# A change to a kernel

A Trainium2 kernel in Tile for eight cores. Each change is traced through the code before it is run; then its result is given, and at the end why.

## The inputs

From the reference program:

~~~python
kernel_name = 'mk_conv_seq_d2_conv_nchw512_r2_c874f6'
~~~

The reference program's inputs, by name, type and shape, before any split over the cores:

~~~text
x: bfloat16 [4, 256, 32, 32]
L0_conv_gn_w: bfloat16 [256]
L0_conv_gn_b: bfloat16 [256]
L0_conv_wq: bfloat16 [256, 256]
L0_conv_bq: bfloat16 [256]
L0_conv_wk: bfloat16 [256, 256]
L0_conv_bk: bfloat16 [256]
L0_conv_wv: bfloat16 [256, 256]
L0_conv_bv: bfloat16 [256]
L0_conv_wo: bfloat16 [256, 256]
L0_conv_bo: bfloat16 [256]
L1_conv_wb: bfloat16 [32, 256]
L1_conv_bb: bfloat16 [32]
L1_conv_wc: bfloat16 [32, 256]
L1_conv_bc: bfloat16 [32]
L1_conv_wd: bfloat16 [256, 256]
L1_conv_bd: bfloat16 [256]
L1_conv_alpha: bfloat16 [1]
L1_conv_beta: bfloat16 [1]
~~~

## The kernel

This version passes the check below.

~~~python
import numpy as np
import ml_dtypes
import concourse.tile as tile
from concourse import bass, mybir
from concourse.libnrt import PhysicalAddress, get_dma_mask_from_physical, logical_to_physical_core_id
BF = mybir.dt.bfloat16
F32 = mybir.dt.float32
AF = mybir.ActivationFunctionType
ALU = mybir.AluOpType
AX = mybir.AxisListType
ET = mybir.EngineType
EPS = 1e-5
def input_shard_spec():
    return {"x": (("core_a", "core_b"), None, None, None)}
def _phys(arm, rank):
    base = arm.logical - arm.logical % 8
    p = logical_to_physical_core_id(base + rank, arm.node_id_4, trn_type="TRN2")
    return PhysicalAddress.from_phys(p, node_id=arm.node_id_4), p
def kernel(tc, ins, outs):
    nc = tc.nc
    PE, ACT, DVE, POOL, SP = nc.tensor, nc.scalar, nc.vector, nc.gpsimd, nc.sync
    cst_np = np.concatenate(
        [np.eye(128), np.kron(np.eye(16), np.ones((8, 8))) / 8.0], axis=1
    ).astype(ml_dtypes.bfloat16)
    cst_d = nc.inline_tensor(cst_np, name="cst_c")
    with (
        tc.sbuf_pool(name="w", bufs=1) as wp,
        tc.sbuf_pool(name="work", bufs=2) as kp,
        tc.psum_pool(name="ps", bufs=2) as pp,
        tc.manual_schedule(engines={ET.PE, ET.Activation, ET.DVE, ET.SP, ET.Pool}),
    ):
        body(tc, nc, ins, outs[0], cst_d, wp, kp, pp, PE, ACT, DVE, POOL, SP)
def body(tc, nc, ins, out, cst_d, wp, kp, pp, PE, ACT, DVE, POOL, SP):
    def W(shape, dt, name):
        return wp.tile(list(shape), dt, name=name)
    def psT(shape=(128, 1024), dt=BF):
        return pp.tile(list(shape), dt, name="T", tag="T")
    def psO(shape=(128, 512), dt=F32):
        return pp.tile(list(shape), dt, name="O", tag="O")
    def psS():
        return pp.tile([128, 1024], F32, name="S", tag="S")
    x_sb = W([128, 2, 1024], BF, "x_sb")
    fcx = [W([128, 4, 128], BF, "fcx0"), W([128, 4, 128], BF, "fcx1")]
    fdx = [W([128, 4, 512], BF, "fdx0"), W([128, 4, 512], BF, "fdx1")]
    x1T = fdx[0][:, :, 256:512]
    x1To = fdx[1][:, :, 256:512]
    gA = W([128, 8, 2, 256], BF, "gA")
    gB = W([128, 8, 256], BF, "gB")
    gC = W([128, 8, 256], BF, "gC")
    cc_cm = tc.collective(
        replica_groups=[list(range(8))],
        shared_outs=[fcx[1][:], fdx[1][:], gA[:], gB[:], gC[:]],
        sems=19,
    )
    cc = cc_cm.__enter__()
    warm = W([128, 512], BF, "warm")
    DVE.memset(warm[:], 0.0)
    ACT.preload_act_table_set("natural_log_exp_and_others")
    xv = ins["x"][0].rearrange("(t p) h w -> p t (h w)", p=128)
    for t in range(2):
        for hh in range(2):
            SP.dma_start(out=x_sb[:, t, hh * 512 : hh * 512 + 512], in_=xv[:, t, hh * 512 : hh * 512 + 512])
    def wload(eng, name):
        t = W([128, 2, 256], BF, name)
        eng.dma_start(out=t[:], in_=ins[name][:, :].rearrange("(t p) c -> p t c", p=128))
        return t
    def row(ap):
        return ap.rearrange("(t p) -> t p", t=1)
    wk = wload(SP, "L0_conv_wk")
    wq = wload(SP, "L0_conv_wq")
    cst = W([128, 256], BF, "cst")
    SP.dma_start(out=cst[:], in_=cst_d[:, :])
    eye = cst[:, 0:128]
    va = W([6, 128], BF, "va")
    for i, n in enumerate(["L0_conv_gn_w", "L0_conv_gn_b", "L0_conv_bq"]):
        POOL.dma_start(out=va[2 * i : 2 * i + 2, :], in_=ins[n][:].rearrange("(t p) -> t p", p=128))
    vb = W([5, 128], BF, "vb")
    POOL.dma_start(out=vb[0:1, 0:32], in_=row(ins["L1_conv_bb"][:]))
    for i, n in enumerate(["L0_conv_bv", "L1_conv_bd"]):
        POOL.dma_start(out=vb[2 * i + 1 : 2 * i + 3, :], in_=ins[n][:].rearrange("(t p) -> t p", p=128))
    wo = wload(SP, "L0_conv_wo")
    wv = wload(SP, "L0_conv_wv")
    bo_row = W([1, 256], BF, "bo_row")
    ab = W([1, 2], BF, "ab")
    SP.dma_start(out=bo_row[:], in_=row(ins["L0_conv_bo"][:]))
    SP.dma_start(out=ab[:, 0:1], in_=row(ins["L1_conv_alpha"][:]))
    SP.dma_start(out=ab[:, 1:2], in_=row(ins["L1_conv_beta"][:]))
    wd = wload(SP, "L1_conv_wd")
    wbc = W([64, 256], BF, "wbc")
    SP.dma_start(out=wbc[0:32, :], in_=ins["L1_conv_wb"][:, :])
    SP.dma_start(out=wbc[32:64, :], in_=ins["L1_conv_wc"][:, :])
    halfv = DVE.partition_id() % 2
    halfp = POOL.partition_id() % 2
    ones = W([1, 128], BF, "ones")
    DVE.memset(ones[:], 1.0)
    mone = W([128, 1], F32, "mone")
    POOL.memset(mone[:], -1.0)
    ws = psS()
    for _ in range(8):
        PE.matmul(ws[:, 0:512], lhsT=warm[:, 0:128], rhs=warm[:], start=True, stop=True)
    grp = W([128, 128], F32, "grp")
    st = W([128, 4, 6], F32, "st")
    m0 = W([128, 2], F32, "m0")
    mv = W([128, 2, 2], F32, "mv")
    sa = W([128, 2], F32, "sa")
    junk = W([128, 512], BF, "junk")
    xT = W([128, 8, 256], BF, "xT")
    def sqm(m):
        DVE.scalar_tensor_tensor(out=m[:, 1:2], in0=m[:, 0:1], scalar=m[:, 0:1], in1=m[:, 1:2], op0=ALU.mult, op1=ALU.add)
    DVE.bn_stats(out=st[:, 0, :], in_=x_sb[:, 0, 0:512])
    ACT.activation(out=junk[:], in_=x_sb[:, 0, 512:1024], func=AF.Copy, scale=1.0 / 1024, accum_out=sa[:, 0:1])
    ACT.activation(out=junk[:], in_=x_sb[:, 0, 512:1024], func=AF.Square, scale=1.0 / 32, accum_out=sa[:, 1:2])
    DVE.bn_stats(out=st[:, 2, :], in_=x_sb[:, 1, 0:512])
    DVE.bn_aggr(out=m0[:], in_=st[:, 0, :])
    DVE.bn_stats(out=st[:, 3, :], in_=x_sb[:, 1, 512:1024])
    sqm(m0[:])
    DVE.bn_aggr(out=mv[:, 1, :], in_=st[:, 2:4, :].rearrange("p a b -> p (a b)"))
    DVE.scalar_tensor_tensor(out=mv[:, 0, :], in0=m0[:], scalar=0.5, in1=sa[:], op0=ALU.mult, op1=ALU.add)
    sqm(mv[:, 1, :])
    ACT.copy(out=grp[:], in_=cst[:, 128:256])
    MT = W([128, 2, 256], BF, "MT")
    MTs = [W([128, 256], BF, "MTs0"), W([128, 256], BF, "MTs1")]
    mps = psS()[:].rearrange("p (a b) -> p a b", a=2)
    for t in range(2):
        for o in range(2):
            PE.matmul(mps[:, t, 0:256], lhsT=wq[:, o, t * 128 : t * 128 + 128], rhs=wk[:, o, :], start=o == 0, stop=o == 1)
    ACT.mul(out=MT[:], in_=mps[:, :, 0:256], mul=1.0 / 16.0)
    gps = psO((128, 8))
    g4 = gps[:, 0:4].rearrange("p (a b) -> p a b", b=2)
    PE.matmul(gps[:, 0:4], lhsT=grp[:], rhs=mv[:].rearrange("p a b -> p (a b)"), start=True, stop=True)
    vps = psT((128, 16))
    PE.transpose(vps[:, 0:6], va[:], eye[0:6, 0:6])
    xtp = [psT(), None]
    def xtr(t):
        for b in range(8):
            PE.transpose(xtp[t][:, b * 128 : b * 128 + 128], x_sb[:, t, b * 128 : b * 128 + 128], eye)
    xtr(0)
    def wtr(w, tp):
        for o in range(2):
            for t in range(2):
                PE.transpose(tp[:, t, o * 128 : o * 128 + 128], w[:, o, t * 128 : t * 128 + 128], eye)
    wop = psO((128, 2, 256), BF)
    wtr(wo, wop)
    gm = W([128, 2], F32, "gm")
    var = W([128, 2], F32, "var")
    nm2 = W([128, 2], F32, "nm2")
    lv = W([128, 2], F32, "lv")
    rstd = W([128, 2], F32, "rstd")
    vc = W([128, 6], F32, "vc")
    vd = W([128, 5], F32, "vd")
    gw16 = W([128, 2], F32, "gw16")
    bq16 = W([128, 2], BF, "bq16")
    gbb = W([128, 2], BF, "gbb")
    DVE.tensor_copy(out=gm[:], in_=g4[:, :, 0])
    DVE.tensor_scalar(out=gw16[:], in0=vps[:, 0:2], scalar1=1.0 / 16, scalar2=None, op0=ALU.mult)
    DVE.scalar_tensor_tensor(out=nm2[:], in0=gm[:], scalar=-1.0, in1=gm[:], op0=ALU.mult, op1=ALU.mult)
    DVE.tensor_scalar(out=bq16[:], in0=vps[:, 4:6], scalar1=1.0 / 16, scalar2=None, op0=ALU.mult)
    DVE.scalar_tensor_tensor(out=var[:], in0=g4[:, :, 1], scalar=EPS, in1=nm2[:], op0=ALU.add, op1=ALU.add)
    DVE.tensor_copy(out=gbb[:], in_=vps[:, 2:4])
    DVE.tensor_copy(out=vc[:], in_=vps[:, 0:6])
    im = ACT.mul(out=MTs[0][:], in_=mps[:, 0, 0:256], mul=gw16[:, 0:1])
    ACT.activation(out=lv[:], in_=var[:], func=AF.Ln)
    ACT.activation(out=rstd[:], in_=lv[:], func=AF.Exp, scale=-0.5)
    im2 = DVE.tensor_scalar(out=MTs[1][:], in0=mps[:, 1, 0:256], scalar1=gw16[:, 1:2], scalar2=None, op0=ALU.mult)
    tc.declare_no_dep(im2.ins, im.ins, reason="separate PSUM banks")
    for t in range(2):
        cs = slice(t * 128, t * 128 + 128)
        for o in range(2):
            PE.matmul(gps[:, 4 + t : 5 + t], lhsT=wk[:, o, cs], rhs=bq16[:, o : o + 1], start=o == 0, stop=False)
        for o in range(2):
            PE.matmul(gps[:, 4 + t : 5 + t], lhsT=MT[:, o, cs], rhs=gbb[:, o : o + 1], start=False, stop=o == 1)
    POOL.tensor_copy(out=vb[0:1, 32:128].rearrange("p (a b) -> p a b", b=32), in_=vb[0:1, 0:32].rearrange("p (a b) -> p a b", a=1).to_broadcast([1, 3, 32]))
    PE.transpose(vps[:, 6:11], vb[:], eye[0:5, 0:5])
    uw = W([128, 2], F32, "uw")
    DVE.tensor_copy(out=uw[:], in_=gps[:, 4:6])
    DVE.tensor_copy(out=vd[:], in_=vps[:, 6:11])
    xtp[1] = psT()
    xtr(1)
    woT = W([128, 2, 256], BF, "woT")
    ACT.copy(out=woT[:], in_=wop[:])
    z = W([128, 2, 512], BF, "z")
    def mkz(b):
        for t in range(2):
            DVE.tensor_scalar(
                out=z[:, t, b * 256 : b * 256 + 256], in0=x_sb[:, t, bass.ds(halfv * 512 + b * 256, 256)],
                scalar1=gm[:, t : t + 1], scalar2=rstd[:, t : t + 1], op0=ALU.subtract, op1=ALU.mult,
            )
    mkz(0)
    s = W([128, 2], F32, "s")
    us = W([128, 2], F32, "us")
    DVE.tensor_tensor(out=s[:], in0=rstd[:], in1=vc[:, 0:2], op=ALU.mult)
    DVE.tensor_tensor(out=us[:], in0=uw[:], in1=s[:], op=ALU.mult)
    u = [W([128, 512], BF, "u0"), W([128, 512], BF, "u1")]
    def mku(b):
        qs = slice(b * 256, b * 256 + 256)
        ups = [psO((128, 256)), psO((128, 256))]
        for k in range(2):
            for t in range(2):
                PE.matmul(ups[t][:], lhsT=MTs[k][:, t * 128 : t * 128 + 128], rhs=z[:, k, qs], start=k == 0, stop=k == 1)
        ACT.activation(out=u[0][:, qs], in_=ups[0][:], func=AF.Identity, scale=s[:, 0:1], bias=us[:, 0:1])
        DVE.tensor_scalar(out=u[1][:, qs], in0=ups[1][:], scalar1=uw[:, 1:2], scalar2=s[:, 1:2], op0=ALU.add, op1=ALU.mult)
    mku(0)
    mkz(1)
    M2 = W([128, 2, 256], BF, "M2")
    M2s = W([128, 2, 256], BF, "M2s")
    ps = psS()[:, 0:512].rearrange("p (a b) -> p a b", a=2)
    for t in range(2):
        for m in range(2):
            PE.matmul(ps[:, t, :], lhsT=wv[:, m, t * 128 : t * 128 + 128], rhs=woT[:, m, :], start=m == 0, stop=m == 1)
    ACT.copy(out=M2[:], in_=ps)
    for t in range(2):
        ACT.mul(out=M2s[:, t, :], in_=ps[:, t, :], mul=s[:, t : t + 1])
    tb = W([128, 2], F32, "tb")
    tbc = W([128, 4, 128], BF, "tbc")
    POOL.tensor_tensor(out=tb[:], in0=gm[:], in1=s[:], op=ALU.mult)
    POOL.tensor_tensor(out=tb[:], in0=vc[:, 2:4], in1=tb[:], op=ALU.subtract)
    for t in range(2):
        POOL.tensor_copy(out=tbc[:, t, :], in_=tb[:, t : t + 1].to_broadcast([128, 128]))
    for t in range(2):
        POOL.tensor_copy(out=tbc[:, 2 + t, :], in_=vd[:, 1 + t : 2 + t].to_broadcast([128, 128]))
    eye2 = W([128, 128], BF, "eye2")
    POOL.tensor_scalar(out=eye2[:], in0=eye, scalar1=2.0, scalar2=None, op0=ALU.mult)
    S = [None] * 4
    nm = [None] * 4
    P = [None] * 4
    l = [None] * 4
    r = [None] * 4
    pt = [None] * 4
    y0 = [None] * 4
    nh = [None] * 4
    fps = [None] * 4
    def sS(i, split=False):
        S[i] = psS()
        q = slice(i * 128, i * 128 + 128)
        if split:
            nh[i] = kp.tile([128, 2], F32, name="nh")
        for hh in range(2):
            ks = slice(hh * 512, hh * 512 + 512)
            for t in range(2):
                im = PE.matmul(S[i][:, ks], lhsT=u[t][:, q], rhs=x_sb[:, t, ks], start=t == 0, stop=t == 1)
                if split and hh:
                    tc.declare_no_dep(im.ins, ir.ins, reason="separate PSUM banks")
            if split:
                ir = DVE.tensor_reduce(out=nh[i][:, hh : hh + 1], in_=S[i][:, ks], axis=AX.X, op=ALU.max, negate=True)
        if split:
            mnh(i)
    def mx(i):
        nm[i] = kp.tile([128, 1], F32, name="nm", bufs=4)
        DVE.tensor_reduce(out=nm[i][:], in_=S[i][:], axis=AX.X, op=ALU.max, negate=True)
    def mnh(i):
        nm[i] = kp.tile([128, 1], F32, name="nm", bufs=4)
        DVE.tensor_tensor(out=nm[i][:], in0=nh[i][:, 0:1], in1=nh[i][:, 1:2], op=ALU.min)
    def mxe(i, e):
        if e == 0:
            nh[i] = kp.tile([128, 2], F32, name="nh")
        DVE.tensor_reduce(
            out=nh[i][:, e : e + 1], in_=S[i][:].rearrange("p (h e n) -> p e h n", h=2, e=2)[:, e],
            axis=AX.XY, op=ALU.max, negate=True,
        )
        if e == 1:
            mnh(i)
    def ex(i):
        P[i] = kp.tile([128, 1024], BF, name="P")
        l[i] = kp.tile([128, 1], F32, name="l", bufs=4)
        ACT.activation(out=P[i][:], in_=S[i][:], func=AF.Exp, bias=nm[i][:, 0:1], accum_out=l[i][:])
    def rc(i, eng=None):
        r[i] = kp.tile([128, 1], F32, name="r", bufs=4)
        if eng is POOL:
            POOL.tensor_tensor(out=r[i][:], in0=l[i][:], in1=mone[:], op=ALU.pow)
        else:
            DVE.reciprocal(out=r[i][:], in_=l[i][:])
    def sT(i, mode="D"):
        if mode == "S":
            tps = [psT((128, 512)), psT((128, 512))]
        else:
            tp = psT()
            tps = [tp[:, 0:512], tp[:, 512:1024]]
        for j in range(8):
            PE.transpose(tps[j // 4][:, (j % 4) * 128 : (j % 4) * 128 + 128], P[i][:, j * 128 : j * 128 + 128], eye)
        if mode == "S":
            pts = [kp.tile([128, 512], BF, name="pa"), kp.tile([128, 512], BF, name="pb")]
            DVE.tensor_copy(out=pts[0][:], in_=tps[0][:])
            ACT.copy(out=pts[1][:], in_=tps[1][:])
        else:
            p2 = kp.tile([128, 1024], BF, name="pt")
            (DVE.tensor_copy if mode == "D" else ACT.copy)(out=p2[:], in_=tp[:])
            pts = [p2[:, 0:512], p2[:, 512:1024]]
        pt[i] = [pts[j // 4][:, (j % 4) * 128 : (j % 4) * 128 + 128] for j in range(8)]
    def sPV(i, mid=None):
        o = psO((128, 2, 128))
        for ct in range(2):
            if ct and mid:
                mid()
            for j in range(8):
                PE.matmul(o[:, ct, :], lhsT=xT[:, j, ct * 128 : ct * 128 + 128], rhs=pt[i][j], start=j == 0, stop=j == 7)
        y0[i] = kp.tile([128, 2, 128], BF, name="y0")
        ACT.copy(out=y0[i][:], in_=o[:])
    def sX(i):
        o = psO((128, 256))
        for ct in range(2):
            PE.matmul(o[:], lhsT=y0[i][:, ct, :], rhs=M2s[:, ct, :], start=ct == 0, stop=ct == 1)
        DVE.scalar_tensor_tensor(out=x1T[:, i, :], in0=o[:], scalar=r[i][:, 0:1], in1=xres[:, i, :], op0=ALU.mult, op1=ALU.add)
    x1 = W([128, 2, 512], BF, "x1")
    fb = W([128, 512], BF, "fb")
    def sTr(i):
        tp = psT((128, 2, 128))
        for t in range(2):
            PE.transpose(tp[:, t, :], x1T[:, i, t * 128 : t * 128 + 128], eye)
        (DVE.tensor_copy if i % 2 else ACT.copy)(out=x1[:, :, i * 128 : i * 128 + 128], in_=tp[:])
    def sF(i):
        q = slice(i * 128, i * 128 + 128)
        if i < 2:
            o = psS()
            fps[i] = [o[:, 0:128], o[:, 128:256], o[:, 512:768]]
        else:
            o = psO() if i == 2 else psT((128, 512), F32)
            fps[i] = [o[:, 0:128], o[:, 128:256], o[:, 256:512]]
        for k in range(2):
            for t in range(2):
                PE.matmul(fps[i][k], lhsT=wbT[:, t, 1 - k], rhs=x1[:, t, q], start=t == 0, stop=t == 1)
        for t in range(2):
            PE.matmul(fps[i][2], lhsT=x1[:, t, q], rhs=wdT[:, t, :], start=t == 0, stop=t == 1)
    def evc(i):
        ACT.copy(out=fcx[0][:, i, :], in_=fps[i][0])
    def evd(i):
        ACT.copy(out=fdx[0][:, i, 0:256], in_=fps[i][2])
    def evb(i):
        ACT.activation(out=fb[:, i * 128 : i * 128 + 128], in_=fps[i][1], func=AF.Identity, bias=vd[:, 0:1])
    sS(0, True)
    ACT.copy(out=xT[:, :, 0:128], in_=xtp[0][:].rearrange("p (a b) -> p a b", b=128))
    mku(1)
    DVE.tensor_copy(out=xT[:, :, 128:256], in_=xtp[1][:].rearrange("p (a b) -> p a b", b=128))
    sS(1)
    ex(0)
    mx(1)
    c2p = psO((128, 260))
    PE.matmul(c2p[:, 256:258], lhsT=ones[:], rhs=ab[:], start=True, stop=True)
    PE.matmul(c2p[:, 0:256], lhsT=ones[:], rhs=bo_row[:], start=True, stop=False)
    for m in range(2):
        PE.matmul(c2p[:, 0:256], lhsT=tbc[:, 2 + m, :], rhs=woT[:, m, :], start=False, stop=False)
    for m in range(2):
        PE.matmul(c2p[:, 0:256], lhsT=tbc[:, m, :], rhs=M2[:, m, :], start=False, stop=m == 1)
    c2c = W([128, 260], F32, "c2c")
    abv = c2c[:, 256:258]
    ACT.copy(out=c2c[:, 0:258], in_=c2p[:, 0:258])
    abd = W([128, 2], F32, "abd")
    POOL.tensor_scalar(out=abd[:], in0=vd[:, 3:5], scalar1=abv[:, 0:1], scalar2=None, op0=ALU.mult)
    xres = W([128, 4, 256], F32, "xres")
    for i in range(4):
        POOL.tensor_tensor(out=xres[:, i, :], in0=xT[:, bass.ds(halfp * 4 + i, 1), :].rearrange("p a b -> p (a b)"), in1=c2c[:, 0:256], op=ALU.add)
    wdT = W([128, 2, 256], BF, "wdT")
    wdp = psO((128, 2, 256), BF)
    wtr(wd, wdp)
    rc(0)
    DVE.tensor_scalar(out=wdT[:], in0=wdp[:], scalar1=abv[:, 0:1], scalar2=None, op0=ALU.mult)
    sT(0)
    ex(1)
    sS(2)
    mx(2)
    rc(1)
    wbT = W([128, 2, 2, 128], BF, "wbT")
    tp = psO((128, 2, 64), BF)
    for t in range(2):
        PE.transpose(tp[:, t, :], wbc[:, t * 128 : t * 128 + 128], eye[0:64, 0:64])
    for t in range(2):
        DVE.tensor_copy(
            out=wbT[:, t].rearrange("p a (r k) -> p a r k", r=4),
            in_=tp[:, t, :].rearrange("p (a r k) -> p a r k", a=2, r=1).to_broadcast([128, 2, 4, 32]),
        )
    sT(1)
    sS(3)
    ex(2)
    mx(3)
    rc(2)
    sPV(0)
    sT(2)
    sX(0)
    ex(3)
    rc(3)
    sPV(1)
    sTr(0)
    sT(3)
    sX(1)
    sPV(2)
    sPV(3, lambda: sX(2))
    sTr(1)
    sF(0)
    evc(0)
    evd(0)
    sX(3)
    sTr(2)
    sF(1)
    evc(1)
    evd(1)
    evb(0)
    evb(1)
    sTr(3)
    sF(2)
    evc(2)
    sF(3)
    evc(3)
    evd(2)
    evd(3)
    evb(2)
    evb(3)
    A = psO((128, 2, 256))
    def attn(src, i, first=False, last=False):
        for ct in range(2):
            PE.matmul(A[:, ct, :], lhsT=src[:, i, ct * 128 : ct * 128 + 128], rhs=src[:, i, :], start=first and ct == 0, stop=last and ct == 1)
    S[0], S[1] = psS(), psS()
    def s1(i, hh, c0, c1, g):
        q = slice(i * 128, i * 128 + 128)
        rows = slice(32 * g, 32 * g + 32)
        PE.matmul(S[i][:, hh * 512 + c0 * 128 : hh * 512 + c1 * 128], lhsT=fb[rows, q], rhs=fcx[hh][rows, c0:c1, :], start=True, stop=True, tile_position=(32 * g, 0))
    for arm in tc.SwitchCoreId([ET.Pool], n=256):
        rank = arm.logical % 8
        pa, p = _phys(arm, rank ^ 1)
        mask = get_dma_mask_from_physical(arm.pa.phys, p)
        for k, i in ((0, 0), (1, 0), (0, 1), (1, 1), (0, 2), (0, 3), (1, 2), (1, 3)):
            ex_t = (fcx, fdx)[k]
            cc.remote_dma(ex_t[1][:, i, :], ex_t[0][:, i, :], remote_sem=cc.sems[4 * k + i], pid=pa.pnc, routing_id=pa.rid, dma_engine_mask=mask)
    for i in range(4):
        cc.wait_inc(cc.sems[i], 16, acquire=[fcx[1][:, i, :]])
    for i in range(4):
        cc.wait_inc(cc.sems[4 + i], 16, acquire=[fdx[1][:, i, :]])
    attn(x1T, 0, first=True)
    attn(x1T, 1)
    for k in range(4):
        s1(k // 2, k % 2, 0, 2, k)
    attn(x1T, 2)
    attn(x1T, 3)
    mxe(0, 0)
    mxe(1, 0)
    for k in range(4):
        s1(k // 2, k % 2, 2, 4, k)
    for i in range(4):
        attn(x1To, i, last=i == 3)
    def pn(i, eng=None):
        eng = eng or DVE
        Pn = kp.tile([128, 1024], BF, name="Pn")
        rc(i, eng)
        eng.tensor_scalar(out=Pn[:], in0=P[i][:], scalar1=r[i][:, 0:1], scalar2=None, op0=ALU.mult)
        P[i] = Pn
    def pv1(G, i, ot, first, last):
        for j in range(8):
            PE.matmul(
                G[:, (i % 2) * 128 : (i % 2) * 128 + 128], lhsT=fdx[j // 4][:, j % 4, ot * 128 : ot * 128 + 128],
                rhs=pt[i][j], start=first and j == 0, stop=last and j == 7,
            )
    def attx(G, g, ot, start, stop):
        gs = slice(g * 256, g * 256 + 256)
        PE.matmul(G, lhsT=eye2[:], rhs=x1[:, ot, gs], start=start, stop=False)
        for dt in range(2):
            PE.matmul(G, lhsT=attT[:, dt, ot * 128 : ot * 128 + 128], rhs=x1[:, dt, gs], start=False, stop=stop and dt == 1)
    mxe(0, 1)
    ex(0)
    mxe(1, 1)
    ex(1)
    mn = W([128, 2], F32, "mn")
    DVE.tensor_reduce(out=mn[:], in_=A[:], axis=AX.X, op=ALU.min)
    dm = psO()
    def dummy(n):
        for _ in range(n):
            PE.matmul(dm[:], lhsT=warm[:, 0:128], rhs=warm[:], start=True, stop=True)
    dummy(2)
    pn(0)
    S[2], S[3] = psS(), psS()
    s1(2, 0, 0, 4, 0)
    s1(2, 1, 0, 4, 1)
    mx(2)
    E = W([128, 2, 256], BF, "E")
    la = W([128, 2], F32, "la")
    def mkE(ct):
        ACT.activation(out=E[:, ct, :], in_=A[:, ct, :], func=AF.Exp, bias=mn[:, ct : ct + 1], scale=-1.0, accum_out=la[:, ct : ct + 1])
    mkE(0)
    sT(0, "S")
    mkE(1)
    s1(3, 0, 0, 4, 2)
    s1(3, 1, 0, 4, 3)
    pn(1)
    ra = W([128, 2], F32, "ra")
    DVE.reciprocal(out=ra[:], in_=la[:])
    ex(2)
    mx(3)
    En = W([128, 2, 256], BF, "En")
    for ct, eng in ((0, POOL), (1, DVE)):
        eng.tensor_scalar(out=En[:, ct, :], in0=E[:, ct, :], scalar1=ra[:, ct : ct + 1], scalar2=abv[:, 1:2], op0=ALU.mult, op1=ALU.mult)
    sT(1, "S")
    pn(2)
    ex(3)
    G = psO((128, 2, 256))
    pv1(G[:, 0], 0, 0, True, False)
    pv1(G[:, 1], 0, 1, False, False)
    tp = psT((128, 2, 256))
    for ct in range(2):
        for t in range(2):
            PE.transpose(tp[:, t, ct * 128 : ct * 128 + 128], En[:, ct, t * 128 : t * 128 + 128], eye)
    attT = W([128, 2, 256], BF, "attT")
    DVE.tensor_copy(out=attT[:], in_=tp[:])
    pv1(G[:, 0], 1, 0, False, False)
    pv1(G[:, 1], 1, 1, False, False)
    attx(G[:, 0], 0, 0, False, False)
    attx(G[:, 1], 0, 1, False, True)
    pn(3)
    for ot in range(2):
        ACT.activation(out=gA[:, 0, ot], in_=G[:, ot], func=AF.Identity, bias=abd[:, ot : ot + 1])
    sT(2, "S")
    G1 = [psO((128, 256)), psO((128, 256))]
    attx(G1[0][:], 1, 0, True, False)
    sT(3, "S")
    pv1(G1[0], 2, 0, False, False)
    attx(G1[1][:], 1, 1, True, False)
    pv1(G1[1], 2, 1, False, False)
    for ot in range(2):
        pv1(G1[ot], 3, ot, False, True)
    DVE.tensor_scalar(out=gB[:, 0], in0=G1[0][:], scalar1=abd[:, 0:1], scalar2=None, op0=ALU.add)
    DVE.tensor_scalar(out=gC[:, 0], in0=G1[1][:], scalar1=abd[:, 1:2], scalar2=None, op0=ALU.add)
    ov = out[:, :, :, :].rearrange("b (t p) (f g h) w -> p t b f g (h w)", p=128, f=2, g=2)
    for arm in tc.SwitchCoreId([ET.Pool, ET.SP], n=256):
        rank = arm.logical % 8
        if rank:
            pa, p = _phys(arm, 0)
            mask = get_dma_mask_from_physical(arm.pa.phys, p)
            for k, gt in enumerate([gA, gB, gC]):
                sem = cc.sems[7 + rank if k == 0 else 13 + 2 * k + rank // 4]
                cc.remote_dma(gt[:, rank], gt[:, 0], remote_sem=sem, pid=pa.pnc, routing_id=pa.rid, dma_engine_mask=mask)
        else:
            def inc(ranks):
                return sum(bin(get_dma_mask_from_physical(_phys(arm, rr)[1], arm.pa.phys)).count("1") for rr in ranks)
            for rr in (0, 1, 3, 5, 4, 7, 2, 6):
                if rr:
                    cc.wait_inc(cc.sems[7 + rr], inc([rr]), acquire=[gA[:, rr]])
                SP.dma_start(out=ov[:, :, rr // 2, rr % 2, 0], in_=gA[:, rr])
            for k, gt in ((1, gB), (2, gC)):
                for far in range(2):
                    rs = slice(far * 4, far * 4 + 4)
                    bs = slice(far * 2, far * 2 + 2)
                    cc.wait_inc(cc.sems[13 + 2 * k + far], inc(range(max(1, far * 4), far * 4 + 4)), acquire=[gt[:, rs]])
                    for f in range(2):
                        SP.dma_start(out=ov[:, k - 1, bs, f, 1], in_=gt[:, rs].rearrange("p (b f) n -> p f b n", f=2)[:, f])
    cc_cm.__exit__(None, None, None)
~~~

## The check

Each version is built for the chip and then run in the instruction-level simulator with its race detector on. The run must end, and the outputs must be finite and agree with the reference within bounds. A version can fail by a data race, a semaphore race, a deadlock, NaN or inf, wrong values, a read of memory that it has not written, or a refusal by the build. The simulator fills memory that was never written with NaN and refuses most reads of bytes that still belong to an earlier tile. Tile gives a tile its slot at its first write; tiles of one tag take their slots in the order in which the code first writes them, while other ready work may be reordered; a deadlock over slots is found when the kernel is built.

## Change 1, to the kernel above

~~~diff
--- before.py
+++ after.py
@@ -218,8 +218,6 @@
         POOL.tensor_copy(out=tbc[:, t, :], in_=tb[:, t : t + 1].to_broadcast([128, 128]))
     for t in range(2):
         POOL.tensor_copy(out=tbc[:, 2 + t, :], in_=vd[:, 1 + t : 2 + t].to_broadcast([128, 128]))
-    eye2 = W([128, 128], BF, "eye2")
-    POOL.tensor_scalar(out=eye2[:], in0=eye, scalar1=2.0, scalar2=None, op0=ALU.mult)
     S = [None] * 4
     nm = [None] * 4
     P = [None] * 4
@@ -253,12 +251,12 @@
     def mxe(i, e):
         if e == 0:
             nh[i] = kp.tile([128, 2], F32, name="nh")
-        DVE.tensor_reduce(
-            out=nh[i][:, e : e + 1], in_=S[i][:].rearrange("p (h e n) -> p e h n", h=2, e=2)[:, e],
-            axis=AX.XY, op=ALU.max, negate=True,
+        im = DVE.tensor_reduce(
+            out=nh[i][:, e : e + 1], in_=S[i][:, e * 512 : e * 512 + 512], axis=AX.X, op=ALU.max, negate=True
         )
         if e == 1:
             mnh(i)
+        return im
     def ex(i):
         P[i] = kp.tile([128, 1024], BF, name="P")
         l[i] = kp.tile([128, 1], F32, name="l", bufs=4)
@@ -270,16 +268,16 @@
         else:
             DVE.reciprocal(out=r[i][:], in_=l[i][:])
     def sT(i, mode="D"):
-        if mode == "S":
+        if mode in ("S", "AA"):
             tps = [psT((128, 512)), psT((128, 512))]
         else:
             tp = psT()
             tps = [tp[:, 0:512], tp[:, 512:1024]]
         for j in range(8):
             PE.transpose(tps[j // 4][:, (j % 4) * 128 : (j % 4) * 128 + 128], P[i][:, j * 128 : j * 128 + 128], eye)
-        if mode == "S":
+        if mode in ("S", "AA"):
             pts = [kp.tile([128, 512], BF, name="pa"), kp.tile([128, 512], BF, name="pb")]
-            DVE.tensor_copy(out=pts[0][:], in_=tps[0][:])
+            (DVE.tensor_copy if mode == "S" else ACT.copy)(out=pts[0][:], in_=tps[0][:])
             ACT.copy(out=pts[1][:], in_=tps[1][:])
         else:
             p2 = kp.tile([128, 1024], BF, name="pt")
@@ -408,10 +406,19 @@
         for ct in range(2):
             PE.matmul(A[:, ct, :], lhsT=src[:, i, ct * 128 : ct * 128 + 128], rhs=src[:, i, :], start=first and ct == 0, stop=last and ct == 1)
     S[0], S[1] = psS(), psS()
-    def s1(i, hh, c0, c1, g):
+    nodep = []
+    def s1(i, c0, c1, hh, k0, k1, g):
         q = slice(i * 128, i * 128 + 128)
         rows = slice(32 * g, 32 * g + 32)
-        PE.matmul(S[i][:, hh * 512 + c0 * 128 : hh * 512 + c1 * 128], lhsT=fb[rows, q], rhs=fcx[hh][rows, c0:c1, :], start=True, stop=True, tile_position=(32 * g, 0))
+        return PE.matmul(S[i][:, c0 * 128 : c1 * 128], lhsT=fb[rows, q], rhs=fcx[hh][rows, k0:k1, :], start=True, stop=True, tile_position=(32 * g, 0))
+    def s1e(e):
+        for hh in range(2):
+            for i in range(2):
+                im = s1(i, 4 * e + 2 * hh, 4 * e + 2 * hh + 2, hh, 2 * e, 2 * e + 2, 2 * hh + i)
+                if e:
+                    tc.declare_no_dep(im.ins, nodep[i].ins, reason="separate PSUM banks")
+    kmap = {i: [(0, 0), (0, 1), (1, 0), (1, 1), (0, 2), (0, 3), (1, 2), (1, 3)] for i in range(2)}
+    kmap.update({i: [(0, 0), (0, 1), (0, 2), (0, 3), (1, 0), (1, 1), (1, 2), (1, 3)] for i in range(2, 4)})
     for arm in tc.SwitchCoreId([ET.Pool], n=256):
         rank = arm.logical % 8
         pa, p = _phys(arm, rank ^ 1)
@@ -423,73 +430,79 @@
         cc.wait_inc(cc.sems[i], 16, acquire=[fcx[1][:, i, :]])
     for i in range(4):
         cc.wait_inc(cc.sems[4 + i], 16, acquire=[fdx[1][:, i, :]])
-    attn(x1T, 0, first=True)
-    attn(x1T, 1)
-    for k in range(4):
-        s1(k // 2, k % 2, 0, 2, k)
-    attn(x1T, 2)
-    attn(x1T, 3)
-    mxe(0, 0)
-    mxe(1, 0)
-    for k in range(4):
-        s1(k // 2, k % 2, 2, 4, k)
+    s1e(0)
+    for i in range(4):
+        attn(x1T, i, first=i == 0)
+    nodep.append(mxe(0, 0))
+    nodep.append(mxe(1, 0))
+    s1e(1)
     for i in range(4):
         attn(x1To, i, last=i == 3)
-    def pn(i, eng=None):
-        eng = eng or DVE
+    x2 = W([128, 2, 512], F32, "x2")
+    def mkx2(g):
+        for t in range(2):
+            POOL.tensor_scalar(
+                out=x2[:, t, g * 256 : g * 256 + 256], in0=x1[:, t, g * 256 : g * 256 + 256],
+                scalar1=2.0, scalar2=abd[:, t : t + 1], op0=ALU.mult, op1=ALU.add,
+            )
+    def evG(dst, G, ot, g):
+        DVE.scalar_tensor_tensor(out=dst, in0=G, scalar=1.0, in1=x2[:, ot, g * 256 : g * 256 + 256], op0=ALU.mult, op1=ALU.add)
+    mkx2(0)
+    def pn(i):
         Pn = kp.tile([128, 1024], BF, name="Pn")
-        rc(i, eng)
-        eng.tensor_scalar(out=Pn[:], in0=P[i][:], scalar1=r[i][:, 0:1], scalar2=None, op0=ALU.mult)
+        rc(i)
+        DVE.tensor_scalar(out=Pn[:], in0=P[i][:], scalar1=r[i][:, 0:1], scalar2=None, op0=ALU.mult)
         P[i] = Pn
     def pv1(G, i, ot, first, last):
         for j in range(8):
+            hh, k = kmap[i][j]
             PE.matmul(
-                G[:, (i % 2) * 128 : (i % 2) * 128 + 128], lhsT=fdx[j // 4][:, j % 4, ot * 128 : ot * 128 + 128],
+                G[:, (i % 2) * 128 : (i % 2) * 128 + 128], lhsT=fdx[hh][:, k, ot * 128 : ot * 128 + 128],
                 rhs=pt[i][j], start=first and j == 0, stop=last and j == 7,
             )
     def attx(G, g, ot, start, stop):
         gs = slice(g * 256, g * 256 + 256)
-        PE.matmul(G, lhsT=eye2[:], rhs=x1[:, ot, gs], start=start, stop=False)
         for dt in range(2):
-            PE.matmul(G, lhsT=attT[:, dt, ot * 128 : ot * 128 + 128], rhs=x1[:, dt, gs], start=False, stop=stop and dt == 1)
+            PE.matmul(G, lhsT=attT[:, dt, ot * 128 : ot * 128 + 128], rhs=x1[:, dt, gs], start=start and dt == 0, stop=stop and dt == 1)
     mxe(0, 1)
     ex(0)
     mxe(1, 1)
     ex(1)
     mn = W([128, 2], F32, "mn")
     DVE.tensor_reduce(out=mn[:], in_=A[:], axis=AX.X, op=ALU.min)
-    dm = psO()
+    G = psO((128, 2, 256))
     def dummy(n):
         for _ in range(n):
-            PE.matmul(dm[:], lhsT=warm[:, 0:128], rhs=warm[:], start=True, stop=True)
+            PE.matmul(G[:].rearrange("p a b -> p (a b)"), lhsT=warm[:, 0:128], rhs=warm[:], start=True, stop=True)
     dummy(2)
     pn(0)
     S[2], S[3] = psS(), psS()
-    s1(2, 0, 0, 4, 0)
-    s1(2, 1, 0, 4, 1)
+    for h in range(2):
+        s1(2, 4 * h, 4 * h + 4, h, 0, 4, h)
     mx(2)
     E = W([128, 2, 256], BF, "E")
     la = W([128, 2], F32, "la")
     def mkE(ct):
         ACT.activation(out=E[:, ct, :], in_=A[:, ct, :], func=AF.Exp, bias=mn[:, ct : ct + 1], scale=-1.0, accum_out=la[:, ct : ct + 1])
+    dummy(1)
     mkE(0)
     sT(0, "S")
     mkE(1)
-    s1(3, 0, 0, 4, 2)
-    s1(3, 1, 0, 4, 3)
+    for h in range(2):
+        s1(3, 4 * h, 4 * h + 4, h, 0, 4, 2 + h)
+    dummy(2)
     pn(1)
     ra = W([128, 2], F32, "ra")
     DVE.reciprocal(out=ra[:], in_=la[:])
     ex(2)
     mx(3)
     En = W([128, 2, 256], BF, "En")
-    for ct, eng in ((0, POOL), (1, DVE)):
-        eng.tensor_scalar(out=En[:, ct, :], in0=E[:, ct, :], scalar1=ra[:, ct : ct + 1], scalar2=abv[:, 1:2], op0=ALU.mult, op1=ALU.mult)
+    for ct in range(2):
+        POOL.tensor_scalar(out=En[:, ct, :], in0=E[:, ct, :], scalar1=ra[:, ct : ct + 1], scalar2=abv[:, 1:2], op0=ALU.mult, op1=ALU.mult)
+    mkx2(1)
+    pv1(G[:, 0], 0, 0, True, False)
     sT(1, "S")
-    pn(2)
     ex(3)
-    G = psO((128, 2, 256))
-    pv1(G[:, 0], 0, 0, True, False)
     pv1(G[:, 1], 0, 1, False, False)
     tp = psT((128, 2, 256))
     for ct in range(2):
@@ -497,24 +510,22 @@
             PE.transpose(tp[:, t, ct * 128 : ct * 128 + 128], En[:, ct, t * 128 : t * 128 + 128], eye)
     attT = W([128, 2, 256], BF, "attT")
     DVE.tensor_copy(out=attT[:], in_=tp[:])
+    pn(2)
     pv1(G[:, 0], 1, 0, False, False)
     pv1(G[:, 1], 1, 1, False, False)
     attx(G[:, 0], 0, 0, False, False)
     attx(G[:, 1], 0, 1, False, True)
+    sT(2, "AA")
     pn(3)
     for ot in range(2):
-        ACT.activation(out=gA[:, 0, ot], in_=G[:, ot], func=AF.Identity, bias=abd[:, ot : ot + 1])
-    sT(2, "S")
-    G1 = [psO((128, 256)), psO((128, 256))]
-    attx(G1[0][:], 1, 0, True, False)
+        evG(gA[:, 0, ot], G[:, ot], ot, 0)
     sT(3, "S")
-    pv1(G1[0], 2, 0, False, False)
-    attx(G1[1][:], 1, 1, True, False)
-    pv1(G1[1], 2, 1, False, False)
+    G1 = [psS()[:, 0:256], psS()[:, 0:256]]
     for ot in range(2):
+        attx(G1[ot], 1, ot, True, False)
+        pv1(G1[ot], 2, ot, False, False)
         pv1(G1[ot], 3, ot, False, True)
-    DVE.tensor_scalar(out=gB[:, 0], in0=G1[0][:], scalar1=abd[:, 0:1], scalar2=None, op0=ALU.add)
-    DVE.tensor_scalar(out=gC[:, 0], in0=G1[1][:], scalar1=abd[:, 1:2], scalar2=None, op0=ALU.add)
+        evG((gB, gC)[ot][:, 0], G1[ot], ot, 1)
     ov = out[:, :, :, :].rearrange("b (t p) (f g h) w -> p t b f g (h w)", p=128, f=2, g=2)
     for arm in tc.SwitchCoreId([ET.Pool, ET.SP], n=256):
         rank = arm.logical % 8
~~~

### Trace

1. The diff, hunk by hunk.
 - `eye2` and its POOL write go.
 - `mxe(i, e)` reads columns `e*512 : e*512+512` of `S[i]` and returns its instruction.
 - `sT` gains mode "AA": tags T, pa, pb, both copies on ACT.
 - `s1` takes column range, `hh`, block range and row group `g`. `s1e` and `kmap` are new, with `declare_no_dep` for e=1.
 - Order becomes `s1e(0)`, four `attn`, two `mxe`, `s1e(1)`.
 - `x2` (F32, 4 KiB per partition), `mkx2` and `evG` are new. `pn` runs on DVE only. `pv1` uses `kmap`. `attx` loses its eye2 matmul.
 - `G` takes the place of `dm`, and more dummies write it.
 - Both halves of `En` are on POOL; `pn(2)` moves later; `gA` is written by `evG`; `G1` moves from tag O to tag S.

2. Is `eye2` still read? Its only reader was the removed `attx` line, which added 2·x1. `mkx2` forms `x1*2.0 + abd[:, t]`, and `evG` adds `x2[:, ot, g*256:...]` to the PSUM sum, with t = ot. The value 2·x1 + attention + bias is kept. `mkx2(0)` reads columns 0–255 of `x1`, written by `sTr(0)` and `sTr(1)`; `mkx2(1)` reads 256–511, from `sTr(2)` and `sTr(3)`. All precede it. POOL touches SBUF only, and `evG` has one PSUM input, `in0`; both operands are legal.

3. Do score columns and value blocks agree? For i=0, e=0, hh=0 the columns are blocks 0–1 and hold (0,0),(0,1). hh=1 gives blocks 2–3 = (1,0),(1,1). e=1 gives blocks 4–5 = (0,2),(0,3) and 6–7 = (1,2),(1,3). `kmap[0]` lists exactly that. For i=2, h=0 fills blocks 0–3 with hh=0 and h=1 fills 4–7 with hh=1; `kmap[2]` matches. The max over two 512-column halves covers all 1024.

4. Is `declare_no_dep` honest? `S[i]` is 4 KiB, two banks. `mxe(i,0)` reads columns 0–511, bank 0. `s1e(1)` writes from column 512, bank 1. `nodep[i]` is indexed by the same i. Nothing collides between DVE and PE there. `mxe(i,1)` and `ex(i)` keep their dependence on the e=1 matmuls.

5. Does `G` keep correct accumulation bits? The dummies write all 512 columns with start=True. Then `pv1(G[:, 0], 0, 0, True, False)` clears the bits of the whole bank. `G[:, 1]` and the i=1 columns meet clear bits and overwrite; `attx` comes after every column is written, so it adds. `G1[ot]`: `attx` starts at dt=0 over 256 columns, then `pv1` of 2 and 3 add. These are two separate S tiles, so neither start clears the other.

6. Slots. O: A takes the slot of `sX(3)`'s tile, G that of `sF(2)`'s, whose readers `evc(2)`, `evd(2)`, `evb(2)` are issued earlier. S: `S[2]` and `S[3]` follow `ex(0)`, `ex(1)`; G1's tiles follow `ex(2)`, `ex(3)`, both needed already by `sT(3)`. T: sT(0) a,b; sT(1) a,b; `tp` a; sT(2) b,a; sT(3) b,a. Each reuse waits for a copy.

7. Is there a cycle across queues? DVE runs copy of sT(1), `attT`, `pn(2)`, `pn(3)`, two `evG`, copy of sT(3). ACT runs `ex(3)`, two sT(2) copies, one sT(3) copy. PE reaches sT(2) after `attx(G)`, which needs `attT`, ahead of `pn(2)` on DVE. `pn(2)` needs `ex(2)` only; its Pn slot was released by sT(0). `pn(3)` needs `ex(3)`, which needs `mx(3)`, earlier on DVE. `P[3]`'s slot is released by `pn(1)`. pa/pb for sT(2) need `pv1` of 0, earlier on PE. No cycle appears.

8. Now the row groups of `s1`. `rows = slice(32 * g, 32 * g + 32)` with `tile_position=(32 * g, 0)`: four different row tiles. Before, `s1(k // 2, k % 2, ..., k)` gave S[0] bank 0 to g=0, S[0] bank 1 to g=1, S[1] bank 0 to g=2, S[1] bank 1 to g=3. In both passes every bank met one row tile.

9. The new `s1e(0)` by hand, with `g = 2 * hh + i`:
 - hh=0,i=0: S[0] columns 0–255, bank 0, g=0.
 - hh=0,i=1: S[1] columns 0–255, bank 0, g=1.
 - hh=1,i=0: S[0] columns 256–511, bank 0, g=2.
 - hh=1,i=1: S[1] columns 256–511, bank 0, g=3.

 So S[0] bank 0 is written by row tiles 0 and 2, and S[1] bank 0 by 1 and 3. `s1e(1)` repeats this in the second banks with the same g. All outputs cover 128 partitions, so every quadrant is shared.

10. Does anything keep g=0 and g=2 apart? Only one short matmul, g=1, lies between them, and it is on another row tile. The Trainium skill's TensorE page says matmuls on distinct row groups run concurrently, with starts about 4 ns apart; 256 columns last over 100 ns warm, so the writes overlap. They are on one engine, so only queue order stands between them. The PSUM page says different row tiles may not access one bank at the same time, that software must order them, and that the measured result is a PSUM collision. Disjoint columns do not help. No semaphore or `stop` line in `s1e` separates them.

11. For comparison, `s1(2, 4*h, 4*h+4, h, 0, 4, h)` puts g=0 in bank 0 and g=1 in bank 1, and `s1(3, ...)` g=2 and g=3 likewise; those remain one row tile per bank. `fb` and `fcx` hold four replicas of the 32 rows, so any g gives right values; values alone would be finite and correct.

12. Weighing. Layout, arithmetic, slots and queues close. What remains is `s1e`: two row tiles write one PSUM bank in flight together, in every trip, with no order between them. If the check follows row-tile overlap, that is a bank conflict; if it treats PE writes as serial, the version would likely pass. The forecast is a PSUM bank conflict, with real doubt about whether the simulator models it.

Verdict before the run: it fails with a data race (chance of passing: 42 in 100).

### Result

The version failed with a data race.

~~~text
concourse.bass_interp.WorkerRaceCondition: Worker process crashed during simulation: 6 (exit code 1)
Worker 6 raised bass_rust.PsumBankConflict: PSUM bank conflict (core 5): PE WRITE(S_580) and the earlier PE WRITE(S_580) both use PSUM bank 2, partitions 0-31, and nothing orders them: the earlier instruction is PE instruction #439 and engine PE is only synchronized with PE instructions through #413. PSUM collision: two Tensor Engine matmuls from different row tiles (stationary operands at SBUF partitions 0 and 64, tiling mode 32x128) write the same PSUM bank quadrant (partitions 0-127 and 0-127) without ordering. The PE array runs different row tiles of one tiling mode concurrently; on trn2 t [cut]
Prior Instruction I-2639 :  PE Matmult out=[dt.float32@S_580_set:[[1024, 128], [1, 256]]] in=[dt.bfloat16@fcx0_106_set:[[512, 32], [1, 256]], dt.bfloat16@fb_296_set:[[512, 32], [1, 128]]] start_tensor_calc=True stop_tensor_calc=True tile_size=(32, 128) tile_position=(0, 0) ldweights=False  layer=timed_kernel
Current Instruction I-2641 :  PE Matmult wait:S[DMAHOSTGEN0_88]>=16 out=[dt.float32@S_580_set+256:[[1024, 128], [1, 256]]] in=[dt.bfloat16@fcx1_107_set+32768:[[512, 32], [1, 256]], dt.bfloat16@fb_296_set+32768:[[512, 32], [1, 128]]] start_tensor_calc=True stop_tensor_calc=True tile_size=(32, 128) tile_position=(64, 0) ldweights=False  update:S[PE_88]++1 layer=timed_kernel
Prior Instruction Traceback:
File "kernel.py", line 32, in kernel
body(tc, nc, ins, outs[0], cst_d, wp, kp, pp, PE, ACT, DVE, POOL, SP)
File "kernel.py", line 433, in body
s1e(0)
File "kernel.py", line 417, in s1e
im = s1(i, 4 * e + 2 * hh, 4 * e + 2 * hh + 2, hh, 2 * e, 2 * e + 2, 2 * hh + i)
File "kernel.py", line 413, in s1
return PE.ma
~~~

## Trying a fix

Steps 9 and 10 already found this. The message's S_580 is S[0] in `s1e(0)`: offset 0 from row tile 0, offset +256 from row tile 64, both in PSUM bank 2. `g` must depend on the output bank, hence on `i` and `e`, never on `hh`.

~~~diff
--- before.py
+++ after.py
@@ -415,5 +415,5 @@
         for hh in range(2):
             for i in range(2):
-                im = s1(i, 4 * e + 2 * hh, 4 * e + 2 * hh + 2, hh, 2 * e, 2 * e + 2, 2 * hh + i)
+                im = s1(i, 4 * e + 2 * hh, 4 * e + 2 * hh + 2, hh, 2 * e, 2 * e + 2, 2 * e + i)
                 if e:
                     tc.declare_no_dep(im.ins, nodep[i].ins, reason="separate PSUM banks")
~~~

With `g = 2 * e + i`, the banks of S[0] meet row tiles 0 and 2 and those of S[1] meet 1 and 3, one each. Both `hh` writes to a bank share a row tile, so queue order suffices. The replicas in `fb` and `fcx` keep the values. Column order, `kmap` and slots stay as they were. The remaining risk is a later fault that the conflict hid, perhaps in the moved tiles or `declare_no_dep`; it looks small. Chance of passing: 88 in 100.

The patched version passed the check.

The run confirms that one row tile per bank clears the conflict; the patched version was not run on a chip. The patch cures the fault and gives up only the overlap of four row tiles per pass, now two. The sentence "`g` must depend on the output bank, hence on `i` and `e`" above is too strong: `g = i` also gives each bank one row tile. No other printed `s1` call needs mending.

## Why change 1 failed

Different row tiles of the array, of one tiling mode, may not write one PSUM bank quadrant at the same time, and software must order them; queue order does not. The rule comes from the Trainium skill's PSUM page. Before the change, `s1(k // 2, k % 2, 0, 2, k)` gave each bank one group. A chip would be harmed: the skill reports error 1004 for such writes at four or more fp32 columns per matmul.

The trace in hindsight. The forecast was right, and steps 9 and 10 decided it. The doubt in step 12, whether the simulator models row-tile overlap, is settled: it does.

To carry over. When matmuls with different `tile_position` rows are regrouped or their output columns are re-laid, list for every PSUM bank quadrant which row tiles write it; two of them of one tiling mode without a wait or an explicit drain between them conflict, even in disjoint columns and on one queue.
